# A change to a kernel

A Trainium2 kernel in raw Bass. Each change is traced through the code before it is run; then its result is given, and at the end why.

## The inputs

From the reference program:

~~~python
kernel_name = 'mk_xattn_ffn_d1_seqx_r2_62bb82'
~~~

The reference program's inputs, by name, type and shape:

~~~text
x: float32 [2, 2048, 512]
ctx_1024: float32 [2, 128, 512]
L0_xattn_Wq: float32 [512, 512]
L0_xattn_Wkv: float32 [512, 1024]
L0_ffn_w_gate: float32 [1536, 512]
L0_ffn_w_up: float32 [1536, 512]
L0_ffn_w_down: float32 [512, 1536]
~~~

## The kernel

This version passes the check below. Parts that the changes do not touch are left out, as marked.

~~~python
from contextlib import ExitStack
import concourse.bass as bass
from concourse import mybir
P = 128
B, S, D = 2, 2048, 512
KV = 128
I = 1536
T = B * S
EPS = 1e-5
QMAX = 32767.0
TINY = 1e-12
BLK = 32
NG = T // 512
TI = 4
KC = D // P
OC = I // P
UPG = OC // 2
NU = NG * UPG
GPB = NG // B
UW = 1024
# ... lines 21 to 35 left out
B_UNIT = 33
STAY = 42
HOLD = (1, 2, 3, 4, 5, 8, 0, 6, 7, 9, 10, 11, 12, 13, 14, 15)
N_LD = 8
def tile_of(i):
    return STAY + i if i < 6 else i - 6
# ... lines 42 to 47 stand in the diff
U16 = mybir.dt.uint16
I32 = mybir.dt.int32
ALU = mybir.AluOpType
ACT = mybir.ActivationFunctionType
AX = mybir.AxisListType
RMAX = bass.bass_isa.ReduceOp.max
def need(eng, sem, value):
    if isinstance(value, int) and value <= 0:
        return
    eng.wait_ge(sem, value)
def build(nc, x, ctx_in, wq_in, wkv_in, wg_in, wu_in, wd_in, out):
    x_v = x.rearrange("b (p j i) d -> b j p (i d)", p=P, j=GPB, i=TI)
    out_v = out.rearrange("b (p j i) d -> b j p (i d)", p=P, j=GPB, i=TI)
    gate_d = nc.dram_tensor("gate_park", [NU, P, UW], F32).ap()
    up_d = nc.dram_tensor("up_park", [NU, P, UW], F32).ap()
    x2_d = nc.dram_tensor("x2_park", [NG, P, TI * D], F32).ap()
# ... lines 64 to 69 stand in the diff
        big = stack.enter_context(nc.sbuf_tensor("big", [P, 51200], F32))
        small = stack.enter_context(nc.sbuf_tensor("small", [P, 1840], F32))
        ps = stack.enter_context(nc.psum_tensor("ps", [P, 8, 512], F32))
        def part(start, words):
            return big[:, start:start + words]
        def cut(start, words):
# ... lines 76 to 83 stand in the diff
        ctxT = part(HT0 + 5120, 1024).rearrange("p (k b s) -> p k b s", k=KC, b=B)
        Vf = part(HT0 + 7168, 1024).rearrange("p (b d) -> p b d", b=B)
        KT = part(HT0 + 6144, 1024).rearrange("p (k s) -> p k s", k=KC)
        wkv = part(HT0 + 8192, 4096).rearrange("p (k n) -> p k n", k=KC)
        wqT = part(HT0 + 12288, 2048).rearrange("p (k n) -> p k n", k=KC)
        wq = part(HT0 + 14336, 2048).rearrange("p (k n) -> p k n", k=KC)
# ... lines 90 to 96 left out
        WG = part(32768, 6144).bitcast(F16).rearrange("p (l k o) -> p l k o", l=2, k=KC)
        WN = part(38912, 6144)
        U0 = 45056
        WU = part(U0, 6144).bitcast(F16).rearrange("p (l k o) -> p l k o", l=2, k=KC)
        WD = part(U0, 6144).bitcast(F16).rearrange("p (l c n) -> p l c n", l=2, c=OC)
        M = part(U0, 1024).rearrange("p (k b s) -> p k b s", k=KC, b=B)
        V = part(U0 + 1024, 1024).bitcast(F16).rearrange("p (l b d) -> p l b d", l=2, b=B)
# ... lines 104 to 108 left out
        shelf = part(HT0, 24576).rearrange("p (j w) -> p j w", j=24)
        Q = part(HT0, 24576).bitcast(I16).rearrange("p (h w) -> p h w", h=NU)
        bench = part(0, 16384).rearrange("p (x w) -> p x w", x=16)
        sign_early = part(HT0 + 2 * UW, UW).bitcast(I16).rearrange("p (s w) -> p s w", s=2)
        sign_late = part(HT0 + 15 * UW, UW).bitcast(I16).rearrange("p (s w) -> p s w", s=2)
        up_out = part(40960, 2048).rearrange("p (s w) -> p s w", s=2)
# ... lines 115 to 130 stand in the diff
        rs1 = cut(288, 32)
        nmax = cut(320, 32)
        rsum = cut(352, 32)
        rinv = cut(384, 32)
        negm = cut(416, 32)
        xsum = cut(192, 32)
# ... lines 137 to 143 left out
        bmax = cut(544, 192)
        binv = cut(736, 192)
        bscl = cut(928, 192)
        ident = cut(1120, 128)
        squares = cut(1248, 256).bitcast(mybir.dt.bfloat16)
        hcol = cut(1544, 32)
# ... lines 150 to 160 stand in the diff
        wg_ld = [sem("wg_ld0"), sem("wg_ld1")]
        wn_ld = {m: sem(f"wn_ld{m}") for m in (1, 2)}
# ... lines 163 to 177 left out
        col_max, col_all = sem("col_max"), sem("col_all")
# ... lines 179 to 181 left out
        u_mm, u_ev, u_mx = sem("u_mm"), sem("u_ev"), sem("u_mx")
        u_st = [sem("u_st0"), sem("u_st1")]
# ... lines 184 to 190 left out
        sinv_d, bact_d, bdve_d = sem("sinv_d"), sem("bact_d"), sem("bdve_d")
        uinv_d, ra_d, o_mx = sem("uinv_d"), sem("ra_d"), sem("o_mx")
# ... lines 193 to 201 stand in the diff
        def batch(g):
# ... lines 203 to 208 stand in the diff
            sp.dma_start(wq, wq_in.rearrange("(k p) n -> p k n", p=P)).then_inc(wq_ld, 16)
            sp.dma_start(wkv[:, :, 0:D], wkv_in.rearrange("(k p) n -> p k n", p=P)[:, :, 0:D]).then_inc(wk_ld, 16)
            sp.dma_start(wkv[:, :, D:2 * D], wkv_in.rearrange("(k p) n -> p k n", p=P)[:, :, D:2 * D]).then_inc(wv_ld, 16)
            for g in range(NG):
                sp.dma_start(X[:, g].rearrange("p i d -> p (i d)"), x_v[g // GPB, g % GPB]).then_inc(x_ld[g], 16)
# ... lines 214 to 218 left out
            with nc.sync.Fori(0, NG) as g:
                sp.wait_ge(x2_d_s, TI * g + TI)
                sp.dma_start(x2_d[g], X[:, g].rearrange("p i d -> p (i d)")).then_inc(x2_st, 16)
            sp.wait_ge(wt_lo, OC)
# ... lines 223 to 297 left out
            def park_up(n):
                sp.wait_ge(u_ev, n + 1)
                sp.dma_start(up_d[n], up_place(n)).then_inc(hold_st if n >= STAY else u_st[n % 2], 16)
            def fetch_product(k):
# ... lines 302 to 304 left out
                else:
                    q = TURN.index(KEPT + BACK.index(x)) if x in BACK[:k] else TURN.index(KEPT + max(
                        j for j in range(len(BENCH)) if BENCH[j] == x))
                    sp.wait_ge((bact_d, bdve_d)[q % 2], q // 2 + 1)
                sp.wait_ge(p_st[k % 4], 16 * (k // 4) + 16)
# ... lines 310 to 318 stand in the diff
                for i in steps(n):
                    if KEPT <= i < KEPT + PARKED:
# ... lines 321 to 330 left out
            for n in range(B_UNIT, NU):
                if n == B_UNIT + 2:
                    for k in range(1, 5):
                        fetch_product(k)
                if n == B_UNIT + 3:
                    for k in range(5, 12):
                        fetch_product(k)
# ... lines 338 to 417 stand in the diff
        def _(pool):
            nc.gpsimd.memset(half, -0.5).then_inc(half_d, 1)
            pool.wait_ge(half_d, 1)
            def rstd1(g):
# ... lines 422 to 426 left out
                nc.gpsimd.tensor_scalar(r, r, SCALE, 1.0, ALU.mult, ALU.mult).then_inc(rs1_d, 1)
            for g in range(2):
                rstd1(g)
            def all_max(k, src, dst):
                pool.wait_ge(col_max, k + 1)
                nc.gpsimd.partition_all_reduce(col[dst], col[src], P, RMAX).then_inc(col_all, 1)
            def quant_weights(at, blocks, base):
# ... lines 434 to 437 left out
                nc.gpsimd.tensor_tensor(wb, wb, inv, ALU.mult).then_inc(w_inv, 1)
                pool.wait_ge(w_inv, base + at + 1)
                nc.gpsimd.tensor_scalar(w, w, ROUND, 1.0, ALU.add, ALU.mult).then_inc(w_rnd, 1)
                pool.wait_ge(w_rnd, 2 * base + 2 * at + 1)
                nc.gpsimd.tensor_scalar(w, w, -ROUND, 1.0, ALU.add, ALU.mult).then_inc(w_rnd, 1)
                pool.wait_ge(w_rnd, 2 * base + 2 * at + 2)
                nc.gpsimd.tensor_tensor(wb, wb, scl, ALU.mult).then_inc(w_deq, 1)
# ... lines 445 to 479 left out
        def _(pe):
# ... lines 481 to 484 left out
            for b in range(B):
                for k in range(KC):
                    mm = turn(ps[:, b, k * P:(k + 1) * P], ctx_sb[:, b, k * P:(k + 1) * P])
                mm.then_inc(pro_mm, 1)
            pe.wait_ge(wq_ld, 16)
            for k in range(KC):
                for m in range(KC):
                    mm = turn(ps[:, 4 + k, m * P:(m + 1) * P], wq[:, k, m * P:(m + 1) * P])
# ... lines 493 to 543 left out
            def attend(n):
# ... lines 545 to 548 left out
                for a, b in ((0, 0), (0, 1), (1, 0)):
                    mm = nc.tensor.matmul(ps[:, 5 + n % 2], PTs[:, n // TI % 2, a, n % TI], V[:, b, batch(n // TI)],
                                          start=(a + b == 0), stop=(a == 1))
                mm.then_inc(av_mm, 1)
            def turn_h(n):
                need(pe, ht_ev, n)
                pe.wait_ge(h2_d, n + 1)
                for k in range(KC):
                    mm = turn(ps[:, 7, k * P:(k + 1) * P], h2[:, n % 4, k * P:(k + 1) * P])
                mm.then_inc(ht_mm, 1)
            def turn_weights(c, bank, gap):
# ... lines 560 to 563 left out
                for k in range(KC):
                    mm = turn(ps[:, bank, k * P:(k + 1) * P], WN[:, c * D + k * P:c * D + (k + 1) * P])
# ... lines 566 to 584 left out
            def unit(w, g, n, done):
                for j in range(2):
                    o = (2 * n + j) * P
                    for k in range(KC):
                        if done is g_mm and isinstance(g, int) and g + n + j == 0:
                            pe.wait_ge(hlo_d, k + 1)
                        for a, b in ((0, 0), (1, 0), (0, 1)):
                            mm = nc.tensor.matmul(ps[:, 2 * (n % 2) + j], w[:, a, k, o:o + P], XT[:, g, b, k],
# ... lines 593 to 608 left out
            pe.wait_ge(wt_lo, OC - 1)
# ... lines 610 to 613 left out
            def raise_unit(g, n):
                b = 2 * ((n + 2) % 4)
                for j in range(2):
                    o = (2 * (n % UPG) + j) * P
                    for k in range(KC):
                        for a, c in ((0, 0), (1, 0), (0, 1)):
                            mm = nc.tensor.matmul(ps[:, b + j], WU[:, a, k, o:o + P], XT[:, g, c, k],
                                                  start=(k == 0 and a + c == 0), stop=(k == KC - 1 and c == 1))
                mm.then_inc(u_mm, 1)
            for n in range(2 * UPG):
                if 2 <= n < 4:
                    pe.wait_ge(g_ev, NU - 4 + n + 1)
                need(pe, u_ev, n - 3)
                raise_unit(n // UPG, n)
            with nc.tensor.Fori(1, NG // 2) as t:
# ... lines 629 to 654 stand in the diff
                return nc.scalar.activation(dst, src, ACT.Copy)
            for b in range(B):
                act.wait_ge(pro_mm, b + 1)
                copy(ctxT[:, :, b], ps[:, b].rearrange("p (k s) -> p k s", k=KC)).then_inc(pro_ev, 1)
            for k in range(KC):
                act.wait_ge(pro_mm, k + 3)
                copy(wqT[:, :, k * P:(k + 1) * P], ps[:, 4 + k].rearrange("p (m s) -> p m s", m=KC)).then_inc(pro_ev, 1)
            for m in range(2):
                act.wait_ge(pro_mm, m + 7)
                copy(KT[:, 2 * m:2 * m + 2], ps[:, 2 + m].rearrange("p (k s) -> p k s", k=2)).then_inc(pro_ev, 1)
            act.wait_ge(pro_mm, 9)
            copy(Vf[:, 0], ps[:, 4]).then_inc(pro_ev, 1)
            for m in range(2):
                act.wait_ge(pro_mm, m + 10)
                copy(M[:, 2 * m:2 * m + 2].rearrange("p k b s -> p k (b s)"),
                     ps[:, 6 + m].rearrange("p (k s) -> p k s", k=2)).then_inc(pro_ev, 1)
            act.wait_ge(pro_mm, 12)
            copy(Vf[:, 1], ps[:, 5]).then_inc(pro_ev, 1)
            NT = NG * TI
            def take_xT(n):
                act.wait_ge(xt_mm, n + 1)
                need(act, sc_mm, n - 1)
                copy(xTs[:, n % 2], ps[:, n % 2].rearrange("p (k t) -> p k t", k=KC)).then_inc(xt_ev, 1)
            def exps(n):
# ... lines 679 to 681 left out
                nc.scalar.activation(Pe[:, i], ps[:, 2 + g % 2, i * P:(i + 1) * P], ACT.Exp, bias=nmax[:, n:n + 1],
                                     scale=rs1[:, n:n + 1], accum_out=rsum[:, n:n + 1]).then_inc(exp_d, 1)
# ... lines 684 to 726 left out
            for k in range(KC):
                nc.scalar.activation(hq[:, 0, k * 512:(k + 1) * 512], HT[:, 0, k], ACT.Copy,
                                     scale=col["xinv"]).then_inc(hq_d, 1)
            def h_int(g):
                need(act, hlo_d, g + KC - 2 if g > 1 else 0)
                nc.scalar.activation(hq[:, g % 2], HT[:, g].rearrange("p k t -> p (k t)"), ACT.Copy,
                                     scale=col["xinv"]).then_inc(hq_d, 1)
# ... lines 734 to 787 left out
            def sigmoid(i):
# ... lines 789 to 793 left out
                nc.scalar.activation(place(i), g_int[:, i % 2], ACT.Sigmoid, scale=col["gsc"]).then_inc(sig_d, 1)
            def settle(q):
# ... lines 796 to 798 left out
                if q >= 2:
                    d = TURN.index((q - 2) // 2)
                    act.wait_ge((bact_d, bdve_d)[d % 2], d // 2 + 1)
                nc.scalar.activation(Q[:, half_of(q)], turned_from(i), ACT.Copy, scale=col["sinv"]).then_inc(bact_d, 1)
            act.wait_ge(ginv_d, 1)
            for n in range(NU):
# ... lines 805 to 812 left out
                if B_UNIT <= n < B_UNIT + 8:
                    for q in range(6 * (n - B_UNIT), 6 * (n - B_UNIT) + 6, 2):
                        settle(q)
                take_up(n)
# ... lines 817 to 839 stand in the diff
            def linked(ins):
                count[0] += 1
                ins.then_inc(link, 1)
                dve.wait_ge(link, count[0])
            def scalar2(dst, src, s1, s2, op0=ALU.mult, op1=ALU.mult):
                linked(nc.vector.tensor_scalar(dst, src, s1, s2, op0, op1))
# ... lines 846 to 863 left out
            def block_scales(m):
                scalar2(bscl, bmax, 1.0 / 7.0, TINY, ALU.mult, ALU.max)
                linked(nc.vector.reciprocal(binv, bscl))
                nc.vector.tensor_reduce(col[f"wmx{m}"], bscl, AX.X, ALU.max).then_inc(col_max, 1)
# ... lines 868 to 904 left out
                    nc.vector.tensor_scalar(r, r, col["vs"], None, ALU.mult).then_inc(rinv_d, 1)
# ... lines 906 to 968 left out
                    nc.vector.tensor_reduce(col["vmx"], Vf, AX.XY, ALU.max, apply_absolute_value=True).then_inc(col_max, 1)
# ... lines 970 to 973 left out
                    nc.vector.tensor_scalar(V[:, 0], Vf, col["vinv"], None, ALU.mult).then_inc(v_d, 1)
                if n == 4:
                    dve.wait_ge(v_d, 1)
                    nc.vector.scalar_tensor_tensor(V[:, 1], Vf, col["vinv"], V[:, 0], ALU.mult, ALU.subtract).then_inc(v_d, 1)
# ... lines 978 to 993 left out
            for k in range(KC):
                src, hi, lo = hq[:, 0, k * 512:(k + 1) * 512], XT[:, 0, 0, k], XT[:, 0, 1, k]
# ... lines 996 to 1000 left out
            def split_h(g):
                hi, lo = (XT[:, g, l].rearrange("p k t -> p (k t)") for l in range(2))
# ... lines 1003 to 1039 left out
            def up_max(n):
                dve.wait_ge(u_ev, n + 1)
                nc.vector.tensor_reduce(ucol[:, n:n + 1], up_place(n), AX.X, ALU.max,
                                        apply_absolute_value=True).then_inc(u_mx, 1)
            def gate_int(i):
# ... lines 1045 to 1047 left out
                nc.vector.tensor_scalar(g_int[:, i % 2], place(i), col["ginv"], None, ALU.mult).then_inc(qdve_d, 1)
            def sig_int(i):
                dve.wait_ge(sig_d, i + 1)
                need(dve, a_mx, i - 1)
                nc.vector.tensor_scalar(s_int[:, i % 2], place(i), 65536.0, 65535.0, ALU.mult, ALU.min).then_inc(r_d, 1)
            def gate_product(i):
# ... lines 1054 to 1056 left out
                nc.vector.tensor_tensor_reduce(place(i), g_abs[:, s], s_int[:, s], 1.0, scol[:, s:s + 1],
                                               ALU.mult, ALU.max, scol[:, s:s + 1]).then_inc(a_mx, 1)
            def settle(q):
                i = TURN[q]
                if KEPT <= i < KEPT + PARKED:
                    dve.wait_ge(p_ld[(i - KEPT) % 4], 16 * ((i - KEPT) // 4) + 16)
                if q >= 2:
# ... lines 1064 to 1069 stand in the diff
                    for i in steps(n):
                        if (i + 1) % 3 and i + 1 < NU:
                            gate_int(i + 1)
                        sig_int(i)
                        gate_product(i)
                if n == B_UNIT:
                    dve.wait_ge(a_mx, NU)
                    nc.vector.tensor_reduce(col["smx"], scol, AX.X, ALU.max).then_inc(col_max, 1)
                    scalar2(col["su"], col["gsc"], 1.0 / 65536.0, 1.0)
                    dve.wait_ge(col_all, 7)
                    quant_scale("ssc", "sinv", "st", "src", "sall", col["su"]).then_inc(sinv_d, 1)
                    dve.wait_ge(sinv_d, 1)
# ... lines 1082 to 1142 stand in the diff
    import numpy as _np
    import concourse.bacc as _bacc
# ... lines 1145 to 1148 left out
    for name in _INS:
        a = _np.ascontiguousarray(inputs[name])
        arrays[f"in_{name}_dram"] = a
        args.append(nc.dram_tensor(f"in_{name}_dram", a.shape, _mybir.dt.from_np(a.dtype), kind="ExternalInput").ap())
    for i, (shape, dtype) in enumerate(_OUTS):
        dt = _mybir.dt.from_np(_np.dtype(dtype))
        args.append(nc.dram_tensor(f"out_{i}_dram", shape, dt, kind="ExternalOutput").ap())
# ... lines 1156 to 1159 left out
~~~

## The check

Each version is built for the chip and then run in the instruction-level simulator with its race detector on. The run must end, and the outputs must be finite and agree with the reference within bounds. A version can fail by a data race, a semaphore race, a deadlock, NaN or inf, wrong values, a read of memory that it has not written, or a refusal by the build. The simulator fills memory that was never written with NaN and refuses most reads of bytes that still belong to an earlier tile. The race detector takes semaphore waits and drains, with what follows from them, as order. Queue order serves between TensorE's matmuls and transposes, except in the row-tile case below; on another engine it does not order a compute instruction's write after an earlier compute instruction's read, whatever the distance. It also counts as data races, when nothing orders them, two engines on one PSUM bank and 32-partition quadrant, reads included; two matmuls from different row tiles of one tiling mode into one bank and quadrant; and two Pool instructions in which different Q7 cores both read or both write the same 16 partitions, the cores being counted from each operand's start partition. A wait on an engine's compute instruction covers its earlier compute instructions. Most reads of SBUF or PSUM bytes last written under another tensor's name are refused, padding included.

## Change 1, to the kernel above

~~~diff
--- before.py
+++ after.py
@@ -42,6 +42,34 @@
 def half_of(q):
     return q if q < 2 else 2 * SHELF[(q - 2) // 2] + q % 2
 HALF = {tile_of(TURN[q]): half_of(q) for q in range(NU)}
+WHOLE = (3, 4, 5, 6)
+SPLIT = (7, 0, 1, 2)
+NS = len(SPLIT) * UPG
+EARLY = (1, 3, 5, 7, 9, 11, 12, 13)
+LOADS = EARLY + tuple(range(14, NU))
+D1_SCALE = 2.0 ** -15
+RING = 4
+def whole(q):
+    return UPG * WHOLE[q // UPG] + q % UPG
+def split(t):
+    return UPG * SPLIT[t // UPG] + t % UPG
+def seen(c):
+    return whole(c // 2) if c % 2 else split(c // 2)
+def plan_bench():
+    slot = {2 * i: HOLD[i] for i in range(6)}
+    slot.update({c: HOLD[6 + i] for i, c in enumerate(EARLY)})
+    after, part_of, part_after, ring = {}, {t: 28 + t for t in range(4)}, {}, []
+    for c in range(NU):
+        t, load = len(part_of), len(slot)
+        if t < NS and 2 * t <= c + 10:
+            part_of[t], part_of[t + 1] = 2 * slot[c], 2 * slot[c] + 1
+            part_after[t] = part_after[t + 1] = c
+        elif load < NU:
+            slot[load], after[load] = slot[c], c
+        else:
+            ring.append((slot[c], c))
+    return slot, after, part_of, part_after, ring
+SLOT, AFTER, PART, PART_AFTER, FREED = plan_bench()
 F32 = mybir.dt.float32
 F16 = mybir.dt.float16
 I16 = mybir.dt.int16
@@ -64,6 +92,7 @@
     wd_d = nc.dram_tensor("wdown_park", [P, 12288], F16).ap()
     sign_d = nc.dram_tensor("sign_park", [NU, P, UW], I16).ap()
     prod_d = nc.dram_tensor("product_park", [PARKED, P, UW], F32).ap()
+    d1_d = nc.dram_tensor("first_park", [len(SPLIT), 2, P, UW], F32).ap()
     with ExitStack() as stack:
         def sem(name):
             return stack.enter_context(nc.semaphore(name))
@@ -76,8 +105,6 @@
             return small[:, start:start + words]
         X = part(0, 16384).rearrange("p (g i d) -> p g i d", g=NG, i=TI)
         XT = part(0, 16384).bitcast(F16).rearrange("p (g l k t) -> p g l k t", g=NG, l=2, k=KC)
-        OT = part(0, 12288).bitcast(F16).rearrange("p (s l c t) -> p s l c t", s=2, l=2, c=OC)
-        ring6 = part(12288, 4096).rearrange("p (s w) -> p s w", s=4)
         HT0 = 16384
         HT = part(HT0, 16384).rearrange("p (g k t) -> p g k t", g=NG, k=KC)
         ctx_sb = part(HT0 + 4096, 1024).rearrange("p (b d) -> p b d", b=B)
@@ -115,16 +142,24 @@
         g_int = part(43008, 1024).bitcast(I16).rearrange("p (s w) -> p s w", s=2)
         g_abs = part(44032, 1024).bitcast(I16).rearrange("p (s w) -> p s w", s=2)
         s_int = cut(0, 1024).bitcast(U16).rearrange("p (s w) -> p s w", s=2)
-        r_abs = part(40960, 2048).bitcast(I16).rearrange("p (s w) -> p s w", s=4)
+        r_int = part(40960, 2048).bitcast(I16).rearrange("p (s w) -> p s w", s=4)
+        sgn_in = part(43008, 2048).bitcast(I16).rearrange("p (s w) -> p s w", s=4)
+        Qf = part(HT0, 24576).bitcast(F16).rearrange("p (h w) -> p h w", h=NU)
+        halves = part(0, 16384).bitcast(F16).rearrange("p (h w) -> p h w", h=32)
         def place(i):
             return shelf[:, SHELF[i]] if i < KEPT else bench[:, BENCH[i - KEPT]]
         def turned_from(i):
             return bench[:, BACK[i - KEPT]] if KEPT <= i < KEPT + PARKED else place(i)
         def up_place(n):
             return bench[:, HOLD[n - STAY]] if n >= STAY else up_out[:, n % 2]
-        qa = part(40960, 1024).bitcast(I16).rearrange("p (s w) -> p s w", s=2)
-        qb = part(41984, 1024).bitcast(I16).rearrange("p (s w) -> p s w", s=2)
         x2_in = part(43008, 2048).rearrange("p (s w) -> p s w", s=2)
+        hi_first = part(44032, 512).bitcast(F16)
+        def ring(e):
+            return bench[:, FREED[e % RING][0]]
+        def hi_place(q):
+            return Qf[:, HALF[split(q - 1)]] if q else hi_first
+        def d1_stage(m):
+            return x2_in[:, 0 if m >= 2 * (len(SPLIT) - 1) else m % 2]
         sign_in = cut(0, 1536).bitcast(I16).rearrange("p (s w) -> p s w", s=3)
         bn = cut(0, 192).rearrange("p (n s) -> p n s", n=32)
         ve = cut(256, 32)
@@ -150,11 +185,11 @@
         gcol = cut(1544, 48)
         ucol = cut(1592, 48)
         scol = cut(1640, 2)
-        ocol = cut(1688, 21)
+        ocol = cut(1688, 2 + NS)
         sc = cut(1736, 64)
         names = ("hmx hall gmx gall umx uall smx sall omx oall wmx0 wall0 wmx1 wall1 wmx2 wall2 "
                  "pw0 pw1 pw2 rpw xs xinv fg gt gsc grc ginv fu usc uinv ut urc st ssc sinv src su ot osc "
-                 "oinv orc oo fin vmx vall vg vs vinv").split()
+                 "oinv orc oo fin vmx vall vg vs vinv okn fin1").split()
         col = {n: sc[:, k:k + 1] for k, n in enumerate(names)}
         x_ld = [sem(f"x_ld{g}") for g in range(NG)]
         ctx_ld, wq_ld, wk_ld, wv_ld = sem("ctx_ld"), sem("wq_ld"), sem("wk_ld"), sem("wv_ld")
@@ -193,9 +228,14 @@
         c_ld = [sem(f"c_ld{x}") for x in range(8)]
         sign_ld = [sem(f"sign_ld{s}") for s in range(3)]
         us_d, hold_st = sem("us_d"), sem("hold_st")
-        r6_ld = [sem(f"r6_ld{s}") for s in range(4)]
+        sgn_ld = [sem(f"sgn_ld{s}") for s in range(4)]
+        sgn_d, pr_d, ph_d = sem("sgn_d"), sem("pr_d"), sem("ph_d")
+        d1_mm, d1_ev, d1_use = sem("d1_mm"), sem("d1_ev"), sem("d1_use")
+        d1_st = [sem("d1_st0"), sem("d1_st1")]
+        it_ld = [sem(f"it_ld{s}") for s in range(RING)]
         uq_d, oq_d, ohi_d, olo_d = sem("uq_d"), sem("oq_d"), sem("ohi_d"), sem("olo_d")
-        dn_mm, fin_d = sem("dn_mm"), sem("fin_d")
+        so_d, rho_d = sem("so_d"), sem("rho_d")
+        dn_mm, sn_mm, first_mm, fin_d = sem("dn_mm"), sem("sn_mm"), sem("first_mm"), sem("fin_d")
         x2_ld = [sem("x2_ld0"), sem("x2_ld1")]
         out_st = [sem("out_st0"), sem("out_st1")]
         block = stack.enter_context(nc.Block())
@@ -203,6 +243,26 @@
             return g // GPB
         def steps(n):
             return range((3 * n + 1) // 2, (3 * n + 4) // 2)
+        def slot_free(eng, c):
+            eng.wait_ge(o_mx, c + 1)
+            if c % 2 == 0:
+                eng.wait_ge(ph_d, c // 2 + 1)
+        def item_u(m):
+            j = m // (2 * UPG)
+            if j == 0:
+                return m
+            return m + 2 * (j - 1) + (2 if m % (2 * UPG) >= 6 else 0)
+        def item_d1(m):
+            j = m // 2
+            if j + 1 == len(SPLIT):
+                return 2 * NS + m
+            return 2 * UPG * (j + 1) + 6 + m
+        def d1_stored(eng, m):
+            last = 2 * (len(SPLIT) - 1)
+            if m >= last:
+                eng.wait_ge(d1_st[0], 16 * (last // 2 + m - last + 1))
+            else:
+                eng.wait_ge(d1_st[m % 2], 16 * (m // 2) + 16)
         @block.sync
         def _(sp):
             sp.dma_start(ctx_sb, ctx_in.rearrange("b s d -> s b d")).then_inc(ctx_ld, 16)
@@ -310,9 +370,18 @@
                 need(sp, p_ld[k % 4], 16 * (k // 4))
                 sp.dma_start(bench[:, x], prod_d[k]).then_inc(p_ld[k % 4], 16)
             def fetch_up_c(c):
-                need(sp, ra_d, c - 15)
-                need(sp, c_ld[c % 8], 16 * ((c - 6) // 8))
-                sp.dma_start(bench[:, HOLD[c % 16]], up_d[c - 6]).then_inc(c_ld[c % 8], 16)
+                l = LOADS.index(c)
+                if c in AFTER:
+                    slot_free(sp, AFTER[c])
+                need(sp, c_ld[l % 8], 16 * (l // 8))
+                sp.dma_start(bench[:, SLOT[c]], up_d[seen(c)]).then_inc(c_ld[l % 8], 16)
+            def fetch_sgn(t):
+                need(sp, sgn_d, t - 3)
+                sp.dma_start(sgn_in[:, t % 4], sign_d[split(t)]).then_inc(sgn_ld[t % 4], 16)
+            def park_d1(m):
+                sp.wait_ge(d1_ev, m + 1)
+                sp.dma_start(d1_d[m // 2, m % 2], d1_stage(m)).then_inc(
+                    d1_st[0 if m >= 2 * (len(SPLIT) - 1) else m % 2], 16)
             for n in range(A_UNITS):
                 if n < 30:
                     first_gates(n)
@@ -338,80 +407,108 @@
                 if n == B_UNIT + 6:
                     for k in range(12, PARKED):
                         fetch_product(k)
+                if n == B_UNIT + 4:
+                    for t in range(4):
+                        fetch_sgn(t)
                 if n == B_UNIT + 9:
                     sp.wait_ge(bact_d, NU // 2)
                     sp.wait_ge(bdve_d, NU // 2)
-                    for c in range(6, 12):
+                    for c in EARLY[:6]:
                         fetch_up_c(c)
                 if n == B_UNIT + 10:
                     sp.wait_ge(u_mm, 7 * UPG)
-                    for c in range(12, 14):
+                    for c in EARLY[6:]:
                         fetch_up_c(c)
+                if B_UNIT + 8 <= n < B_UNIT + 13:
+                    for t in range(4 * (n - B_UNIT - 7), 4 * (n - B_UNIT - 7) + 4):
+                        fetch_sgn(t)
                 park_up(n)
             sp.wait_ge(u_mm, NU)
-            for s in range(2):
-                sp.wait_ge(u_st[s], 16 * STAY // 2)
-            for c in range(14, 16):
-                fetch_up_c(c)
-            sp.wait_ge(hold_st, 16 * (NU - STAY))
-            for c in range(16, 40):
-                fetch_up_c(c)
             wd_v = wd_d.rearrange("p (l c n) -> p l c n", l=2, c=OC)
             for r in range(UPG):
                 sp.dma_start(WD[:, :, 2 * r:2 * r + 2], wd_v[:, :, 2 * r:2 * r + 2]).then_inc(wd_ld[r], 16)
-                c = 40 + r
+            sp.wait_ge(hold_st, 16 * (NU - STAY))
+            m = 0
+            for c in range(14, NU):
                 fetch_up_c(c)
-            for c in range(46, NU):
-                fetch_up_c(c)
-            def fetch_sign(n, s):
-                need(sp, us_d, n - 2)
-                sp.dma_start(sign_in[:, s], sign_d[n]).then_inc(sign_ld[s], 16)
-            for n in range(3):
-                fetch_sign(n, n)
-            sp.wait_ge(ra_d, NU)
-            for s in range(4):
-                sp.dma_start(ring6[:, s], up_d[s]).then_inc(r6_ld[s], 16)
+                if m < 6 and AFTER[c] >= 12 * (m // 2) + 18 + 2 * (m % 2):
+                    park_d1(m)
+                    m += 1
+            def fetch_sign(q):
+                need(sp, us_d, q - 2)
+                sp.dma_start(sign_in[:, q % 3], sign_d[whole(q)]).then_inc(sign_ld[q % 3], 16)
+            def item_used(e):
+                for m in range(2 * NS):
+                    if item_u(m) == e:
+                        sp.wait_ge(uq_d, m + 1)
+                for m in range(2 * len(SPLIT)):
+                    if item_d1(m) == e:
+                        sp.wait_ge(d1_use, m + 1)
+            def fetch_u(m):
+                e = item_u(m)
+                if e < RING:
+                    slot_free(sp, FREED[e][1])
+                else:
+                    item_used(e - RING)
+                tile = split(m // 2) if m % 2 else whole(m // 2)
+                sp.dma_start(ring(e), up_d[tile]).then_inc(it_ld[e % RING], 16)
+            def fetch_d1(m):
+                e = item_d1(m)
+                item_used(e - RING)
+                d1_stored(sp, m)
+                sp.dma_start(ring(e), d1_d[m // 2, m % 2]).then_inc(it_ld[e % RING], 16)
+            for q in range(3):
+                fetch_sign(q)
+            for m in range(4):
+                fetch_u(m)
             sp.wait_ge(x2_st, 16 * NG)
-            sp.wait_ge(o_mx, NU)
-            def fetch_x2(g, r):
+            def fetch_x2(f, r):
+                g = SPLIT[f // 2] if f % 2 else WHOLE[f // 2]
+                need(sp, out_st[r], 16 * f)
                 sp.dma_start(x2_in[:, r], x2_d[g, :, r * UW:(r + 1) * UW]).then_inc(x2_ld[r], 16)
-            def store_out(b, j, g, r):
-                sp.wait_ge(fin_d, 2 * g + r + 1)
-                sp.dma_start(out_v[b, j, :, r * UW:(r + 1) * UW], x2_in[:, r]).then_inc(out_st[r], 16)
-            def fetch_up(n, s, r):
-                sp.wait_ge(uq_d, n - 3)
-                sp.dma_start(ring6[:, s], up_d[n]).then_inc(r6_ld[s], 16)
-                fetch_sign(n - 1, r)
+            def store_out(f, r):
+                g = SPLIT[f // 2] if f % 2 else WHOLE[f // 2]
+                sp.wait_ge(fin_d, 2 * f + r + 1)
+                sp.dma_start(out_v[g // GPB, g % GPB, :, r * UW:(r + 1) * UW], x2_in[:, r]).then_inc(out_st[r], 16)
+            def fetch_pair(q):
+                if 2 <= q < NS:
+                    for m in (2 * q, 2 * q + 1):
+                        fetch_u(m)
+                if 1 <= q < NS - 2:
+                    fetch_sign(q + 2)
+            for k in range(UPG):
+                fetch_pair(k)
+                if k == 2:
+                    park_d1(2 * (len(SPLIT) - 1))
+                if k == 3:
+                    park_d1(2 * (len(SPLIT) - 1) + 1)
+                if k == 4:
+                    d1_stored(sp, 2 * (len(SPLIT) - 1) + 1)
+                    fetch_x2(0, 0)
+                    sp.wait_ge(first_mm, 1)
+                    d1_stored(sp, 2 * (len(SPLIT) - 1) - 1)
+                    fetch_x2(0, 1)
+            for j in range(1, len(SPLIT)):
+                for k in range(UPG):
+                    fetch_pair(UPG * j + k)
+                    for r in range(2):
+                        if k == 0:
+                            store_out(2 * j - 2, r)
+                        if k == 1:
+                            fetch_x2(2 * j - 1, r)
+                        if k == 2:
+                            fetch_d1(2 * j - 2 + r)
+                        if k == 3:
+                            store_out(2 * j - 1, r)
+                        if k == 4:
+                            fetch_x2(2 * j, r)
             for r in range(2):
-                fetch_x2(0, r)
-            for n in range(4, 2 * UPG):
-                fetch_up(n, n % 4, (n - 1) % 3)
-            for s in range(2):
-                for n in range(UPG):
-                    fetch_up((s + 2) * UPG + n, (s * UPG + n) % 4, (n - 1) % 3)
-                for r in range(2):
-                    store_out(0, s, s, r)
-                for r in range(2):
-                    sp.wait_ge(out_st[r], 16 * (s + 1))
-                    fetch_x2(s + 1, r)
-            for t in range(1, 3):
-                for s in range(2):
-                    g = 2 * t + s
-                    for n in range(UPG):
-                        fetch_up((g + 2) * UPG + n, (s * UPG + n) % 4, (n - 1) % 3)
-                    for r in range(2):
-                        store_out(batch(g), g % GPB, g, r)
-                    for r in range(2):
-                        sp.wait_ge(out_st[r], 16 * (g + 1))
-                        fetch_x2(g + 1, r)
-            fetch_sign(NU - 1, (NU - 1) % 3)
-            for g in range(NG - 2, NG):
-                for r in range(2):
-                    store_out(g // GPB, g % GPB, g, r)
-                if g < NG - 1:
-                    for r in range(2):
-                        sp.wait_ge(out_st[r], 16 * (g + 1))
-                        fetch_x2(g + 1, r)
+                store_out(NG - 2, r)
+                fetch_d1(2 * len(SPLIT) - 2 + r)
+            for r in range(2):
+                fetch_x2(NG - 1, r)
+            for r in range(2):
+                store_out(NG - 1, r)
             for r in range(2):
                 sp.wait_ge(out_st[r], 16 * NG)
         @block.gpsimd
@@ -629,26 +726,63 @@
                 for n in range(2 * UPG):
                     pe.wait_ge(u_ev, 2 * UPG * t + n - 3)
                     raise_unit(2 * t + n // UPG, n)
-            def down(g, s):
-                need(pe, fin_d, 2 * g - 2)
+            def first_pass(j):
+                b0 = 4 * (j % 2)
+                need(pe, d1_ev, 2 * j - 2)
                 for n in range(UPG):
-                    if s == 0 and isinstance(g, int):
+                    t = UPG * j + n
+                    if j == 0:
                         pe.wait_ge(wd_ld[n], 16)
-                    pe.wait_ge(olo_d, g * UPG + n + 1)
+                    pe.wait_ge(ph_d, t + 1)
                     for i in range(TI):
-                        for c in (2 * n, 2 * n + 1):
+                        for c in range(2):
+                            for b in range(2):
+                                mm = nc.tensor.matmul(ps[:, b0 + i], halves[:, PART[t], c * 512 + i * P:c * 512 + i * P + P],
+                                                      WD[:, b, 2 * n + c], start=(n == 0 and c + b == 0),
+                                                      stop=(n == UPG - 1 and c + b == 2))
+                        if n == UPG - 1 and i % 2:
+                            mm.then_inc(d1_mm, 1)
+            def down_whole(j):
+                need(pe, fin_d, 4 * j - 2)
+                if j == 0:
+                    pe.wait_ge(d1_ev, 6)
+                for n in range(UPG):
+                    q = UPG * j + n
+                    pe.wait_ge(ohi_d, q + 1)
+                    pe.wait_ge(olo_d, q + 1)
+                    for i in range(TI):
+                        for c in range(2):
+                            at = slice(c * 512 + i * P, c * 512 + i * P + P)
                             for a, b in ((0, 0), (0, 1), (1, 0)):
-                                mm = nc.tensor.matmul(ps[:, 4 * s + i], OT[:, s, a, c, i * P:(i + 1) * P], WD[:, b, c],
-                                                      start=(c == 0 and a + b == 0), stop=(c == OC - 1 and a == 1))
+                                o = Qf[:, HALF[whole(q)], at] if a else hi_place(q)[:, at]
+                                mm = nc.tensor.matmul(ps[:, i], o, WD[:, b, 2 * n + c], start=(n == 0 and c + a + b == 0),
+                                                      stop=(n == UPG - 1 and c + a == 2))
                         if n == UPG - 1 and i % 2:
                             mm.then_inc(dn_mm, 1)
-            pe.wait_ge(o_mx, NU)
+                    if q == 0:
+                        mm.then_inc(first_mm, 1)
+            def down_split(j):
+                need(pe, fin_d, 4 * j)
+                if j == 0:
+                    pe.wait_ge(d1_ev, 2 * len(SPLIT))
+                for n in range(UPG):
+                    t = UPG * j + n
+                    pe.wait_ge(rho_d, t + 1)
+                    for i in range(TI):
+                        for c in range(2):
+                            at = slice(c * 512 + i * P, c * 512 + i * P + P)
+                            mm = nc.tensor.matmul(ps[:, 4 + i], halves[:, PART[t], at], WD[:, 0, 2 * n + c],
+                                                  start=(n == 0 and c == 0), stop=(n == UPG - 1 and c == 1))
+                        if n == UPG - 1 and i % 2:
+                            mm.then_inc(sn_mm, 1)
+            pe.wait_ge(u_ev, NU)
+            pe.wait_ge(u_mx, NU)
             keep_warm(12, cut(1544, 96), 96)
-            down(0, 0)
-            down(1, 1)
-            with nc.tensor.Fori(1, NG // 2) as t:
-                for s in range(2):
-                    down(2 * t + s, s)
+            for j in range(len(SPLIT)):
+                first_pass(j)
+            for j in range(len(SPLIT)):
+                down_whole(j)
+                down_split(j)
         @block.scalar
         def _(act):
             def copy(dst, src):
@@ -817,23 +951,62 @@
             act.wait_ge(uinv_d, 1)
             for s in range(2):
                 act.wait_ge(u_st[s], 16 * STAY // 2)
-            for c in range(NU):
-                if c >= 6:
-                    act.wait_ge(c_ld[c % 8], 16 * ((c - 6) // 8) + 16)
+            def up_int(c):
+                if c in LOADS:
+                    l = LOADS.index(c)
+                    act.wait_ge(c_ld[l % 8], 16 * (l // 8) + 16)
                 need(act, o_mx, c - 3)
-                nc.scalar.activation(r_abs[:, c % 4], bench[:, HOLD[c % 16]], ACT.Abs, scale=col["uinv"]).then_inc(ra_d, 1)
-            def up_int(t, k):
-                s = k % 4
-                n = 12 * t + k
-                act.wait_ge(r6_ld[s], 16 * (3 * t + k // 4) + 16)
-                need(act, oq_d, n - 1)
-                nc.scalar.activation(qa[:, k % 2], ring6[:, s], ACT.Copy, scale=col["uinv"]).then_inc(uq_d, 1)
-            act.wait_ge(o_mx, NU)
-            for k in range(12):
-                up_int(0, k)
-            with nc.scalar.Fori(1, 4) as t:
-                for k in range(12):
-                    up_int(t, k)
+                nc.scalar.activation(r_int[:, c % 4], bench[:, SLOT[c]], ACT.Abs if c % 2 else ACT.Copy,
+                                     scale=col["uinv"]).then_inc(ra_d, 1)
+            def product_hi(t):
+                act.wait_ge(pr_d, t + 1)
+                if t in PART_AFTER:
+                    slot_free(act, PART_AFTER[t])
+                nc.scalar.activation(halves[:, PART[t]], bench[:, SLOT[2 * t]], ACT.Copy, scale=D1_SCALE).then_inc(ph_d, 1)
+            def take_d1(m):
+                act.wait_ge(d1_mm, m + 1)
+                if m == 2 * len(SPLIT) - 2:
+                    d1_stored(act, m - 2)
+                elif m == 2 * len(SPLIT) - 1:
+                    d1_stored(act, m - 1)
+                elif m >= 2:
+                    d1_stored(act, m - 2)
+                b = 4 * (m // 2 % 2) + 2 * (m % 2)
+                copy(d1_stage(m), ps[:, b:b + 2].rearrange("p b w -> p (b w)")).then_inc(d1_ev, 1)
+            for t in range(NS):
+                up_int(2 * t)
+                up_int(2 * t + 1)
+                if t < 2:
+                    product_hi(t)
+                if t >= 3:
+                    product_hi(t - 1)
+                if t >= 8 and t % UPG in (2, 3):
+                    take_d1(2 * ((t - 8) // UPG) + (t - 8) % UPG)
+            product_hi(NS - 1)
+            def down_int(m):
+                e = item_u(m)
+                act.wait_ge(it_ld[e % RING], 16 * (e // RING) + 16)
+                if m < 4:
+                    act.wait_ge(o_mx, NU)
+                elif m % 2:
+                    act.wait_ge(so_d, m // 2 - 1)
+                else:
+                    act.wait_ge(oq_d, m // 2 - 1)
+                nc.scalar.activation(r_int[:, m % 4], ring(e), ACT.Copy, scale=col["uinv"]).then_inc(uq_d, 1)
+            def down_hi(q):
+                act.wait_ge(oq_d, q + 1)
+                if q:
+                    act.wait_ge(rho_d, q)
+                nc.scalar.activation(hi_place(q), Q[:, HALF[whole(q)]], ACT.Copy).then_inc(ohi_d, 1)
+            for q in range(NS):
+                down_int(2 * q)
+                down_int(2 * q + 1)
+                if q == 0:
+                    for s in range(2):
+                        d1_stored(act, 2 * len(SPLIT) - 4 + s)
+                down_hi(q)
+                if q in (1, 2):
+                    take_d1(2 * (len(SPLIT) - 1) + q - 1)
         @block.vector
         def _(dve):
             count = [0]
@@ -1064,6 +1237,13 @@
                     d = TURN.index((q - 2) // 2)
                     dve.wait_ge((bact_d, bdve_d)[d % 2], d // 2 + 1)
                 nc.vector.tensor_scalar(Q[:, half_of(q)], turned_from(i), col["sinv"], None, ALU.mult).then_inc(bdve_d, 1)
+            def give_sign(t):
+                if t == 0:
+                    dve.wait_ge(bact_d, NU // 2)
+                    dve.wait_ge(bdve_d, NU // 2)
+                h = HALF[split(t)]
+                dve.wait_ge(sgn_ld[t % 4], 16 * (t // 4) + 16)
+                nc.vector.tensor_tensor(Q[:, h], Q[:, h], sgn_in[:, t % 4], ALU.mult).then_inc(sgn_d, 1)
             dve.wait_ge(ginv_d, 1)
             for n in range(NU):
                 if n < A_UNITS:
@@ -1082,61 +1262,102 @@
                 if B_UNIT <= n < B_UNIT + 8:
                     for q in range(6 * (n - B_UNIT) + 1, 6 * (n - B_UNIT) + 6, 2):
                         settle(q)
+                if B_UNIT + 8 <= n < B_UNIT + 14:
+                    for t in range(4 * (n - B_UNIT - 8), 4 * (n - B_UNIT - 8) + 4):
+                        give_sign(t)
                 up_max(n)
             dve.wait_ge(u_mx, NU)
             nc.vector.tensor_reduce(col["umx"], ucol, AX.X, ALU.max).then_inc(col_max, 1)
             dve.wait_ge(col_all, 8)
             quant_scale("usc", "uinv", "ut", "urc", "uall", col["fu"]).then_inc(uinv_d, 1)
             scalar2(col["oo"], col["ssc"], col["usc"], 1.0)
-            for c in range(NU):
-                v = STAY + c if c < 6 else c - 6
-                b = 2 * (c % 4)
+            dve.wait_ge(hold_st, 16 * (NU - STAY))
+            dve.wait_ge(sgn_d, NS)
+            for t in range(NS):
+                at = bench[:, SLOT[2 * t]]
+                dve.wait_ge(ra_d, 2 * t + 1)
+                nc.vector.tensor_tensor(at, r_int[:, 2 * t % 4], Q[:, HALF[split(t)]], ALU.mult).then_inc(pr_d, 1)
+                dve.wait_ge(pr_d, t + 1)
+                nc.vector.tensor_reduce(ocol[:, 2 + t:3 + t], at, AX.X, ALU.max, apply_absolute_value=True).then_inc(o_mx, 1)
+                c = 2 * t + 1
+                s = t % 2
                 dve.wait_ge(ra_d, c + 1)
-                need(dve, o_mx, c - 1)
-                nc.vector.tensor_tensor_reduce(ps[:, b:b + 2].rearrange("p b w -> p (b w)"), r_abs[:, c % 4], Q[:, HALF[v]], 1.0,
-                                               ocol[:, c % 2:c % 2 + 1], ALU.mult, ALU.max,
-                                               ocol[:, c % 2:c % 2 + 1]).then_inc(o_mx, 1)
+                need(dve, o_mx, c - 3)
+                nc.vector.tensor_tensor_reduce(bench[:, SLOT[c]], r_int[:, c % 4], Q[:, HALF[whole(t)]], 1.0,
+                                               ocol[:, s:s + 1], ALU.mult, ALU.max, ocol[:, s:s + 1]).then_inc(o_mx, 1)
             dve.wait_ge(o_mx, NU)
-            nc.vector.tensor_reduce(col["omx"], ocol[:, 0:2], AX.X, ALU.max).then_inc(col_max, 1)
+            nc.vector.tensor_reduce(col["omx"], ocol, AX.X, ALU.max).then_inc(col_max, 1)
+            def sign_up(q):
+                dve.wait_ge(uq_d, 2 * q + 1)
+                dve.wait_ge(sign_ld[q % 3], 16 * (q // 3) + 16)
+                r = r_int[:, 2 * q % 4]
+                nc.vector.tensor_tensor(r, r, sign_in[:, q % 3], ALU.mult).then_inc(us_d, 1)
+            def whole_int(q):
+                dve.wait_ge(us_d, q + 1)
+                h = HALF[whole(q)]
+                nc.vector.scalar_tensor_tensor(Q[:, h], r_int[:, 2 * q % 4], col["oinv"], Q[:, h], ALU.mult,
+                                               ALU.mult).then_inc(oq_d, 1)
+            def whole_lo(q):
+                dve.wait_ge(ohi_d, q + 1)
+                h = HALF[whole(q)]
+                nc.vector.tensor_tensor(Qf[:, h], Q[:, h], hi_place(q), ALU.subtract).then_inc(olo_d, 1)
+            def split_int(t):
+                dve.wait_ge(uq_d, 2 * t + 2)
+                h = HALF[split(t)]
+                nc.vector.scalar_tensor_tensor(Q[:, h], r_int[:, (2 * t + 1) % 4], col["oinv"], Q[:, h], ALU.mult,
+                                               ALU.mult).then_inc(so_d, 1)
+            def split_rest(t):
+                dve.wait_ge(so_d, t + 1)
+                part_t = halves[:, PART[t]]
+                nc.vector.scalar_tensor_tensor(part_t, part_t, col["okn"], Q[:, HALF[split(t)]], ALU.mult,
+                                               ALU.add).then_inc(rho_d, 1)
+            def finish(f, r):
+                done, b = (sn_mm, 4) if f % 2 else (dn_mm, 0)
+                dve.wait_ge(done, 2 * (f // 2) + r + 1)
+                if f % 2:
+                    dve.wait_ge(d1_use, 2 * (f // 2) + r + 1)
+                else:
+                    dve.wait_ge(x2_ld[r], 16 * f + 16)
+                nc.vector.scalar_tensor_tensor(x2_in[:, r], ps[:, b + 2 * r:b + 2 * r + 2].rearrange("p b w -> p (b w)"),
+                                               col["fin"], x2_in[:, r], ALU.mult, ALU.add).then_inc(fin_d, 1)
+            def add_first(j, r):
+                m = 2 * j + r
+                e = item_d1(m)
+                dve.wait_ge(x2_ld[r], 16 * (2 * j + 1) + 16)
+                dve.wait_ge(it_ld[e % RING], 16 * (e // RING) + 16)
+                nc.vector.scalar_tensor_tensor(x2_in[:, r], ring(e), col["fin1"], x2_in[:, r], ALU.mult,
+                                               ALU.add).then_inc(d1_use, 1)
+            sign_up(0)
             dve.wait_ge(col_all, 9)
             linked(quant_scale("osc", "oinv", "ot", "orc", "oall", col["oo"]))
-            scalar2(col["fin"], col["osc"], col["pw2"], 1.0)
-            def o_int(t, k):
-                n = 12 * t + k
-                s, c = k // UPG, 2 * (k % UPG)
-                hi = OT[:, s, 0, c:c + 2].rearrange("p c t -> p (c t)")
-                lo = OT[:, s, 1, c:c + 2].rearrange("p c t -> p (c t)")
-                if k % UPG == 0:
-                    need(dve, dn_mm, 2 * (2 * t + s) - 2)
-                dve.wait_ge(uq_d, n + 1)
-                dve.wait_ge(sign_ld[k % 3], 16 * (4 * t + k // 3) + 16)
-                nc.vector.tensor_tensor(qa[:, k % 2], qa[:, k % 2], sign_in[:, k % 3], ALU.mult).then_inc(us_d, 1)
-                dve.wait_ge(us_d, n + 1)
-                nc.vector.scalar_tensor_tensor(qb[:, k % 2], qa[:, k % 2], col["oinv"], Q[:, HALF[n]], ALU.mult,
-                                               ALU.mult).then_inc(oq_d, 1)
-                dve.wait_ge(oq_d, n + 1)
-                nc.vector.tensor_copy(hi, qb[:, k % 2]).then_inc(ohi_d, 1)
-                dve.wait_ge(ohi_d, n + 1)
-                nc.vector.tensor_tensor(lo, qb[:, k % 2], hi, ALU.subtract).then_inc(olo_d, 1)
-            def finish(g, s):
-                for r in range(2):
-                    dve.wait_ge(dn_mm, 2 * g + r + 1)
-                    dve.wait_ge(x2_ld[r], 16 * g + 16)
-                    nc.vector.scalar_tensor_tensor(x2_in[:, r], ps[:, 4 * s + 2 * r:4 * s + 2 * r + 2].rearrange("p b w -> p (b w)"),
-                                                   col["fin"], x2_in[:, r], ALU.mult, ALU.add).then_inc(fin_d, 1)
-            for k in range(UPG):
-                o_int(0, k)
-            for k in range(UPG, 2 * UPG):
-                o_int(0, k)
-            finish(0, 0)
-            for t in range(1, 4):
+            for j in range(len(SPLIT)):
+                if j:
+                    for r in range(2):
+                        finish(2 * j - 2, r)
                 for k in range(UPG):
-                    o_int(t, k)
-                finish(2 * t - 1, 1)
-                for k in range(UPG, 2 * UPG):
-                    o_int(t, k)
-                finish(2 * t, 0)
-            finish(NG - 1, 1)
+                    q = UPG * j + k
+                    if j and k == 3:
+                        for r in range(2):
+                            add_first(j - 1, r)
+                        for r in range(2):
+                            finish(2 * j - 1, r)
+                    if q:
+                        sign_up(q)
+                    whole_int(q)
+                    if q == 0:
+                        scalar2(col["okn"], col["oinv"], -1.0 / D1_SCALE, 1.0)
+                    split_int(q)
+                    whole_lo(q)
+                    split_rest(q)
+                    if q == 0:
+                        scalar2(col["fin"], col["osc"], col["pw2"], 1.0)
+                        scalar2(col["fin1"], col["fin"], col["oinv"], 1.0 / D1_SCALE)
+            for r in range(2):
+                finish(NG - 2, r)
+            for r in range(2):
+                add_first(len(SPLIT) - 1, r)
+            for r in range(2):
+                finish(NG - 1, r)
 _INS = ['x', 'ctx_1024', 'L0_xattn_Wq', 'L0_xattn_Wkv', 'L0_ffn_w_gate', 'L0_ffn_w_up', 'L0_ffn_w_down']
 _OUTS = [((B, S, D), 'float32')]
 def kernel(**inputs):
~~~

### Trace

1. The diff, in order.
   - Constants and `plan_bench`: the order of 48 items (even `c` = split tiles, odd = whole tiles), bench slots `SLOT`, `AFTER`, `PART`, `FREED`.
   - `d1_d`: a DRAM park for four first passes, two halves each.
   - Views: `OT`, `ring6`, `qa`, `qb` go; `r_int`, `sgn_in`, `Qf`, `halves`, `hi_first`, `ring`, `d1_stage` come.
   - `ocol` widens to 26 words; `okn`, `fin1` join `names`; new semaphores, among them `d1_st`, `it_ld`, `sgn_ld`.
   - Helpers: `slot_free`, `item_u`, `item_d1`, `d1_stored`.
   - SP: early sign fetches, reordered loads, `park_d1`, ring fetches, output schedule.
   - PE: `first_pass`, `down_whole`, `down_split` on PSUM banks 0-7.
   - ACT: `up_int`, `product_hi`, `take_d1`, `down_int`, `down_hi`.
   - DVE: `give_sign`, products, whole and split integer steps, `add_first`, `finish`.

2. Small spaces. `ocol` = `cut(1688, 2 + NS)` with NS = 24 ends at 1714, below `sc` at 1736. `names` has 48 + 2 = 50 entries in 64 words. `hi_first` is words 44032-44543, the first half of `x2_in[:, 1]`; this is why `d1_stage` sends m = 6 and 7 to slot 0. These fit.

3. `plan_bench` by hand. `slot` starts with 6 + 8 = 14 entries; `part_of` with 4.
   - c=0: t=4, 8 <= 10, so parts 4,5 take slot 1.
   - c=1: t=6, 12 <= 11 fails, so load 14 takes slot 0, `after[14] = 1`.
   - c=2: 12 <= 12, parts 6,7.
   - c=3,4,5: loads 15,16,17. c=6: 16 <= 16, parts 8,9.
   - Then a part pair at c=10, 14, 18, 22, 26, 30, 34, which brings t to 24.
   
   That is ten part pairs. Loads 14..47 are 34, so they consume the other c up to 43 (44 - 10 = 34). Hence `AFTER[46] = 42`, `AFTER[47] = 43`, and c=44..47 go to `ring`: four entries, agreeing with `RING = 4`.

4. Do the early loads touch live XT? XT[g] fills bench slots 2g and 2g+1. `EARLY[:6]` sit in slots 0, 6, 7, 9, 10, 11 (g up to 5); SP has waited `u_ev` for unit 41 by then. Items 12, 13 sit in slots 12, 13 (g=6), behind `u_mm` 42. Parts 0-3 are in slots 14, 15 and are written by ACT after its last `take_up`. Closed.

5. Were the fetched up tiles stored? SP's removed `u_st` waits covered this from c=14 on. c=14 onward is behind `slot_free`, so behind `o_mx`, hence `ra_d`, and ACT waits `act.wait_ge(u_st[s], 16 * STAY // 2)` before the first `up_int`. Closed for c >= 14; the earlier ones lean on the reuse wait of `up_out`, whose line is left out.

6. Product loop. `up_int(c)` reads its slot and increments `ra_d`; DVE writes that slot after `ra_d` c+1. `r_int[:, c % 4]` is reused after `o_mx` c-3, which covers item c-4. At t=0 the product waits `sgn_d` 24. `product_hi(10)` needs `slot_free` of c=10: `o_mx` 11 and `ph_d` 6, both before item 20. No cycle there.

7. Signs. `fetch_sgn(t)` waits `sgn_d` t-3 for its four slots, and DVE gives four per unit from n=41. SP at n=42 fetches t=8..11 and needs `sgn_d` 8; DVE's `give_sign` for 4..7 at n=42 needs unit 41's `u_ev` and the sign fetches for 4..7, already issued. Whether `sign_d[42..45]` is stored by n=37 depends on lines left out.

8. `park_d1` in the load loop: `if m < 6 and AFTER[c] >= 12 * (m // 2) + 18 + 2 * (m % 2):`. Thresholds for m = 0..5: 18, 20, 30, 32, 42, 44.
   - m=0: c=27 has AFTER 19, the first at least 18. Parked, needing `d1_ev` 1; ACT produces that at t=8 from items up to 17, all loaded.
   - m=1: c=28, AFTER 20.
   - m=2 and m=3: AFTER 31 (c=36) and 32 (c=37).
   - m=4: c=46, AFTER 42.
   - m=5: c=47, AFTER 43. Is 43 >= 44? It is not, and the loop ends.

9. Is m=5 parked elsewhere? The only later calls are `park_d1(2 * (len(SPLIT) - 1))` and `park_d1(2 * (len(SPLIT) - 1) + 1)`, that is m=6 and 7. Nothing issues m=5, and all SP lines after the loop are printed.

10. Who waits for it? ACT, at q=0 in the down loop: `d1_stored(act, 2 * len(SPLIT) - 4 + s)`, so m=4 and m=5. For m=5 that is `eng.wait_ge(d1_st[m % 2], 16 * (m // 2) + 16)`: `d1_st[1]` at least 48. Increments of `d1_st[1]` come from odd m below 6: m=1 and m=3 only, 32 in all. m=6 and 7 increment `d1_st[0]`. A recount of step 3 agrees with the four-entry ring, so 43 stands as the largest AFTER.

11. Is that wait reached? `take_d1(5)` at t=21 waits `d1_mm` 6 and `d1_stored` m=3 (32, met), and `down_int(0)`, `down_int(1)` wait `it_ld` and `o_mx` 48, which can be met. ACT then stops before `down_hi(0)`. `ohi_d` stays 0, so DVE stops in `whole_lo(0)`, PE in `down_whole(0)`, SP later on `uq_d` or on the missing `d1_ev`. The Trainium skill's page on debugging hangs names an unsatisfiable semaphore wait as a usual cause.

12. Remaining places, briefly. The algebra agrees: `okn` = -32768·oinv removes what `fin1` = fin·oinv·32768 adds back. PE bank groups 0-3 and 4-7 alternate behind `d1_ev` and `fin_d`. Products scaled by 2^-15 stay below 32768, within fp16.

13. Weighing. The unseen sign-store order in step 7 is only possible. The missing `park_d1(5)` holds on every schedule, since the plan is computed in Python, and `d1_st[1]` stops at 32 against a wait for 48. The forecast is a hang at ACT's first `down_hi`.

Verdict before the run: it deadlocks (chance of passing: 4 in 100).

### Result

The version deadlocked.

~~~text
DeadlockException: Deadlock detected!
simulate(): machine quiescent with 9 timeline(s) still parked — deadlock:
  The program has branches, so an instruction said to be still to come may never run.
  Core 0: ACT is stuck at I-6123 (EventSemaphore, just before kernel.py:1000): d1_st1 (Sem236) is 32 and must be >= 48. Everything found on this core that adds to it has run; SP I-753 (DMACopy, kernel.py:383) is the last in program order.
  Core 0: PL is stuck at I-8262 (EventSemaphore, just after kernel.py:529): barrier_Pool_Activation_PE_DVE_SP_gather (Sem96) is 0 and must be >= 4. SP I-8259 (Drain, just after kernel.py:472) would add 1, but comes 115 instructions after I-811, where SP is stuck; 3 more instructions would add to it.
  Core 0: DVE is stuck at I-7916 (TensorTensor, kernel.py:1303): ohi_d (Sem243) is 0 and must be >= 1. ACT I-6124 (Activation, kernel.py:1000) would add 1, but comes 1 instruction after I-6123, where ACT is stuck; 23 more instructions would add to it.
  Core 0: SP is stuck at I-811 (DMACopy, kernel.py:439): us_d (Sem223) is 1 and must be >= 2. DVE I-7925 (TensorTensor, kernel.py:1294) would add 1, but comes 5 instructions after I-7916, where DVE is stuck; 22 more instructions would add to it.
  Core 0: PE is stuck at I-3682 (EventSemaphore, just before kernel.py:758): ohi_d (Sem243) is 0 and must be >= 1. A
~~~

## Trying a fix

Steps 8 to 10 found this fault: `d1_st1` at 32 against 48 on ACT's line is step 10's count, and the DVE, SP and PE lines follow from it. Threshold 43 suits `AFTER[47]`; dropping the factor 2 leaves the other five parks where they are.

~~~diff
--- before.py
+++ after.py
@@ -432,5 +432,5 @@
             for c in range(14, NU):
                 fetch_up_c(c)
-                if m < 6 and AFTER[c] >= 12 * (m // 2) + 18 + 2 * (m % 2):
+                if m < 6 and AFTER[c] >= 12 * (m // 2) + 18 + m % 2:
                     park_d1(m)
                     m += 1
~~~

Thresholds become 18, 19, 30, 31, 42, 43, so m=5 is parked at c=47 and `d1_st[1]` reaches 48. SP then waits for `d1_ev` 6, which ACT gives at t=21 from items already loaded, so no cycle appears. The down phase runs for the first time; its ring numbering, `fin_d` counts and `hi_first` reuse agree on paper. A hidden race or wrong value there is the main risk. Chance of passing: 85 in 100.

The patched version passed the check.

The run confirms the threshold: m=5 is parked on the trip c=47, and the down phase ends with right values in the simulator; the patched version was not run on a chip. It cures the fault, keeps the other five parks on their trips and gives up no part of the change. The forecast's "runs for the first time" is false: the failing run had entered that phase, with `us_d` at 1. The printed code shows no other store under a threshold that its loop does not reach.

## Why change 1 failed

A store under a test in an unrolled loop exists only if the test holds on some trip: the Python test decides it when the kernel is built. Before the change these parks and their waits did not exist, and the printed loop from `B_UNIT` calls `park_up` on every trip, without a test. A chip would hang too, because by the code no instruction supplies the increment; the Trainium skill's page on debugging hangs names an unsatisfiable wait as a usual cause.

The trace in hindsight. The forecast of a hang at ACT's first `down_hi` was right, and steps 8 to 10 decided it; recounted, they hold, as do the ten part pairs and the four ring entries of step 3. Step 11 is right on ACT, DVE and PE, but its words for SP, "later on `uq_d` or on the missing `d1_ev`", are false: SP stood on `us_d`, 1 against 2, in a sign fetch. Steps 5 and 7 left doubts on left-out lines. That the patched version passes with the same early fetches settles those orders, for the simulator.

To carry over. Where a change issues stores from a loop under a threshold, compare the last threshold with the largest value the loop reaches, and count the increments issued against the highest value any engine waits for.
